# A change to a kernel

A Trainium2 kernel in raw Bass. Each change is traced through the code before it is run; then its result is given, and at the end why.

## The inputs

From the reference program:

~~~python
kernel_name = 'mk_decoder_preln_d2_seqx_r8_0bd736'
~~~

The reference program's inputs, by name, type and shape:

~~~text
x: float32 [16, 256, 128]
ctx_512: float32 [16, 64, 64]
L0_attn_in_proj_w: float32 [512, 128]
L0_attn_conv_w: float32 [256, 1, 4]
L0_attn_conv_b: float32 [256]
L0_attn_x_proj_w: float32 [40, 256]
L0_attn_dt_proj_w: float32 [256, 8]
L0_attn_dt_proj_b: float32 [256]
L0_attn_A_log: float32 [256, 16]
L0_attn_D: float32 [256]
L0_attn_out_proj_w: float32 [128, 256]
L0_attn_gate_w: float32 [8, 128]
L0_attn_w1: float32 [8, 512, 128]
L0_attn_w2: float32 [8, 128, 512]
L0_xattn_Wk: float32 [128, 128]
L0_xattn_bk: float32 [128]
L0_xattn_Wq: float32 [128, 128]
L0_xattn_bq: float32 [128]
L0_xattn_Wv: float32 [128, 128]
L0_xattn_bv: float32 [128]
L0_xattn_Wck: float32 [64, 128]
L0_xattn_bck: float32 [128]
L0_xattn_Wcq: float32 [128, 128]
L0_xattn_bcq: float32 [128]
L0_xattn_Wcv: float32 [64, 128]
L0_xattn_bcv: float32 [128]
L0_xattn_Wp: float32 [128, 128]
L0_xattn_bp: float32 [128]
L0_ffn_clip_x: float32 [1]
L0_ffn_clip_down: float32 [1]
L0_ffn_w_gate: float32 [352, 128]
L0_ffn_w_up: float32 [352, 128]
L0_ffn_w_down: float32 [128, 352]
L1_attn_w_in: float32 [128, 128]
L1_attn_w_out: float32 [128, 128]
L1_attn_w_gate: float32 [128, 128]
L1_attn_b_gate: float32 [128]
L1_attn_log_decay: float32 [64]
L1_attn_frequency: float32 [64]
L1_attn_coupling: float32 [4, 16, 16]
L1_attn_w_mlp1: float32 [512, 128]
L1_attn_b_mlp1: float32 [512]
L1_attn_w_mlp2: float32 [128, 512]
L1_attn_b_mlp2: float32 [128]
L1_attn_ln1_g: float32 [128]
L1_attn_ln1_b: float32 [128]
L1_attn_ln2_g: float32 [128]
L1_attn_ln2_b: float32 [128]
L1_xattn_ln1_g: float32 [128]
L1_xattn_ln1_b: float32 [128]
L1_xattn_ln2_g: float32 [128]
L1_xattn_ln2_b: float32 [128]
L1_xattn_a1_wq: float32 [16, 128, 32]
L1_xattn_a1_wk: float32 [16, 128, 32]
L1_xattn_a1_wv: float32 [16, 128, 32]
L1_xattn_a1_li1_w: float32 [512, 128]
L1_xattn_a1_li1_b: float32 [128]
L1_xattn_a1_lnx_g: float32 [128]
L1_xattn_a1_lnx_b: float32 [128]
L1_xattn_a1_lny_g: float32 [128]
L1_xattn_a1_lny_b: float32 [128]
L1_xattn_a1_ln3_g: float32 [128]
L1_xattn_a1_ln3_b: float32 [128]
L1_xattn_a1_li2_w: float32 [128, 512]
L1_xattn_a1_li2_b: float32 [512]
L1_xattn_a1_li3_w: float32 [512, 128]
L1_xattn_a1_li3_b: float32 [128]
L1_xattn_a2_wq: float32 [16, 128, 32]
L1_xattn_a2_wk: float32 [16, 64, 32]
L1_xattn_a2_wv: float32 [16, 64, 32]
L1_xattn_a2_li1_w: float32 [512, 128]
L1_xattn_a2_li1_b: float32 [128]
L1_xattn_a2_lnx_g: float32 [128]
L1_xattn_a2_lnx_b: float32 [128]
L1_xattn_a2_lny_g: float32 [64]
L1_xattn_a2_lny_b: float32 [64]
L1_xattn_a2_ln3_g: float32 [128]
L1_xattn_a2_ln3_b: float32 [128]
L1_xattn_a2_li2_w: float32 [128, 512]
L1_xattn_a2_li2_b: float32 [512]
L1_xattn_a2_li3_w: float32 [512, 128]
L1_xattn_a2_li3_b: float32 [128]
L1_ffn_Wr: float32 [8, 128]
L1_ffn_W1: float32 [8, 512, 128]
L1_ffn_W2: float32 [8, 128, 256]
~~~

## The kernel

This version passes the check below. Parts that the changes do not touch are left out, as marked.

~~~python
import itertools
import math
from contextlib import ExitStack
import concourse.bass as bass
from concourse import mybir
F32 = mybir.dt.float32
BF16 = mybir.dt.bfloat16
I32 = mybir.dt.int32
U32 = mybir.dt.uint32
ACT = mybir.ActivationFunctionType
ALU = mybir.AluOpType
AX_X = mybir.AxisListType.X
P = 128
NB, L = 16, 256
NT = NB * L // P
# ... lines 16 to 33 left out
class Steps:
# ... lines 35 to 38 left out
    def begin(self, turn):
        if isinstance(turn, int):
            if self.origin is None:
# ... lines 42 to 46 left out
        else:
            if self.origin is None:
# ... lines 49 to 165 left out
def mamba(nc, xres, rt, ident, dram, mtag, store):
# ... lines 167 to 170 left out
    E, T = 8, 8
    LUMPS = NT // T
# ... lines 173 to 177 left out
    with ExitStack() as ctx:
# ... lines 179 to 229 left out
        before = sc.sb("before", [P, P])
# ... lines 231 to 233 left out
        both = sc.sb("both", [P, T, E])
# ... lines 235 to 260 left out
        names = ("weights", "zeroed", "selected", "setup", "step", "h_ready", "xn_ready", "rr_ready", "turned",
# ... lines 262 to 265 left out
                 "consts", "rturned", "rowT_ready", "logits", "lgs_ready", "doubled", "chosen", "split", "shared", "ranked", "slotted",
                 "run_ready", "counted", "route_step")
        S = {n: sc.sem(n) for n in names}
# ... lines 269 to 283 left out
        def routed(t):
            return (t - 6) // 4 if isinstance(t, int) and t in (6, 10, 14) else None
# ... lines 286 to 296 left out
        def _(pool):
# ... lines 298 to 306 left out
                pool.wait_ge(S["means"], 2 if isinstance(t, int) and t == 0 else 4)
                wait(pool, S["xn_ready"], t)
                nc.gpsimd.tensor_tensor(norm.rstd[:], rows(var, t), norm.power[:], ALU.pow).then_inc(norm.rstd_ready, 1)
                pool.wait_ge(norm.rstd_ready, t + 1)
                rstd = norm.rstd[:, :, 0]
                nc.gpsimd.tensor_tensor(shift[:], cols(nmean, t), rstd, ALU.mult).then_inc(S["shifts"], 1)
                st.do(nc.gpsimd.tensor_tensor(ss[:], rows(stat, t)[:, :, 7], rstd, ALU.mult))
                st.do(nc.gpsimd.tensor_tensor(ss[:], ss[:], rstd, ALU.mult))
                st.done(nc.gpsimd.tensor_tensor(rr[:], ss[:], norm.power[:, :, 0], ALU.pow))
                st.hold(spare)
                nc.gpsimd.tensor_scalar(rr[:], rr[:], 1e12 * math.sqrt(C), None, ALU.min).then_inc(S["rr_ready"], 1)
            def split(t, s):
                pool.wait_ge(S["bc_copied"], t + 1)
                pool.wait_ge(S["high_ready"], t + 1)
                wait(pool, S["bc_ready"], (t - 1) * SP)
                st.done(nc.gpsimd.tensor_tensor(bcr[:], bc[:], bc3[s][0:32, :], ALU.subtract))
                st.hold(spare)
                st.done(nc.gpsimd.tensor_copy(bc3[s][32:64, :], bcr[:]))
                st.hold(spare)
                st.do(nc.gpsimd.tensor_copy(bcm[:], bcr[:]))
                nc.gpsimd.tensor_tensor(bc3[s][64:96, :], bcr[:], bcm[:], ALU.subtract).then_inc(S["bc3_ready"], 1)
                pool.wait_ge(S["bc3_ready"], t + 1)
                st.hold(spare)
            def lost_part(t):
                pool.wait_ge(S["kept_part"], 2 * t + 2)
                st.do(nc.gpsimd.tensor_tensor(lost[:], em[:], part[:], ALU.subtract))
                pool.wait_ge(S["mag_ready"], 4 * t + 4)
                nc.gpsimd.tensor_tensor(pos[:], pos[:], lost[:], ALU.add).then_inc(S["pos_ready"], 1)
            def grow(t):
                pool.wait_ge(S["h_ready"], t + 1)
                nc.gpsimd.tensor_tensor(rows(xres, t), rows(xres, t), h[:], ALU.add).then_inc(S["grown"], 1)
            def steps_in(t, s):
                pool.wait_ge(S["lg_ready"], t + 1)
                pool.wait_ge(S["pos_ready"], t + 1)
                wait(pool, S["decayed"], 2 * t)
                nc.gpsimd.tensor_tensor(delta[:], pos[:], lg[:], ALU.add).then_inc(S["delta_ready"], 1)
                pool.wait_ge(S["delta_ready"], t + 1)
                wait(pool, S["bc_used"], (t - 1) * SP + NG)
                nc.gpsimd.tensor_tensor(du[:], delta[:], u[s][:], ALU.mult).then_inc(S["du_ready"], 1)
            def root_out(t):
                pool.wait_ge(S["oss_ready"], t + 1)
                wait(pool, S["x2_ready"], t)
                st.done(nc.gpsimd.tensor_tensor(orr[:], oss[:], norm.power[:, :, 0], ALU.pow))
                st.hold(spare)
                nc.gpsimd.tensor_scalar(orr[:], orr[:], 1e12, math.sqrt(C), ALU.min, ALU.mult).then_inc(S["orr_ready"], 1)
            front(0)
            grow(0)
            split(0, 0)
            lost_part(0)
            steps_in(0, 0)
            exact = dict(allow_small_or_imprecise_dtypes=True)
            pool.iota(col[:], pattern=[[0, T], [1, E]], base=0, channel_multiplier=0, **exact).then_inc(S["consts"], 1)
            pool.iota(first12[:, :, C], pattern=[[1, NT]], base=0, channel_multiplier=NT, **exact).then_inc(S["consts"], 1)
            pool.iota(turn_w[:], pattern=[[0, E], [XW, CAP // XW]], base=0, channel_multiplier=0, **exact).then_inc(S["consts"], 1)
            pool.iota(tile_no[:], pattern=[[1, J], [0, E]], base=0, channel_multiplier=0, **exact).then_inc(S["consts"], 1)
            pool.memset(ones[:], 1.0).then_inc(S["consts"], 1)
            pool.memset(run[:], 0.0).then_inc(S["consts"], 1)
            pool.memset(before[:], 0.0).then_inc(S["consts"], 1)
            pool.wait_ge(S["consts"], 7)
            pool.affine_select(out=before[:], in_=before[:], compare_op=ALU.is_ge, fill=1.0, base=0,
                               pattern=[[-1, P]], channel_multiplier=1).then_inc(S["consts"], 1)
            pool.wait_ge(S["consts"], 8)
            pool.wait_ge(filled, 32 * BLANKS)
            def sets(lump, lo, hi):
                pool.wait_ge(S["doubled"], 2 * lump + 2)
                pool.wait_ge(S["shared"], 2 * lump + 2)
                pool.wait_ge(S["slotted"], lump + 1)
                for i in range(lump * T + lo, lump * T + hi):
                    rt.send(nc, xs, i)
            for t, s, more in batches(pool):
                st.begin(t)
                lot, k = ((t - 7) // 4, (t - 7) % 4) if t >= 7 else (None, 0)
                if more:
                    front(t + 1)
                    grow(t + 1)
                if lot is not None and k < 3:
                    sets(lot, 3 * k, 3 * k + 2)
                if more:
                    split(t + 1, 1 - s)
                    lost_part(t + 1)
# ... lines 387 to 396 stand in the diff
                ac.wait_ge(S["shifts"], t + 1)
                wait(ac, S["grown"], t)
                for g in range(TB):
                    ins = nc.scalar.activation(h[:, g, :], row2(xres, t, g), ACT.Identity, bias=shift[:, g:g + 1],
                                               scale=norm.rstd[:, g, :])
                ins.then_inc(S["h_ready"], 1)
            def unit(t, s):
                ac.wait_ge(S["rr_ready"], t + 1)
                ac.wait_ge(S["h_ready"], t + 1)
                wait(ac, S["turned"], t - 1)
                wait(ac, S["kept"], t - 1)
                for g in range(TB):
                    ins = nc.scalar.activation(xn[s][:, g, :], h[:, g, :], ACT.Copy, scale=rr[:, g:g + 1])
                ins.then_inc(S["xn_ready"], 1)
            def size_out(t):
                ac.wait_ge(S["out_ready"], t + 1)
                wait(ac, S["orr_ready"], t)
                for g in range(TB):
                    ins = nc.scalar.activation(osq[:, g, :], outP[:, g, :], ACT.Square, accum_out=oss[:, g:g + 1])
# ... lines 416 to 421 stand in the diff
            def rows_in(t):
                ac.wait_ge(S["rturned"], t + 1)
                wait(ac, S["logits"], t)
                nc.scalar.activation(rowT[:], rturnP, ACT.Copy).then_inc(S["rowT_ready"], 1)
            def gates_in(t):
                ac.wait_ge(S["logits"], t + 1)
                nc.scalar.activation(rows(lgs, t), gateP, ACT.Copy).then_inc(S["lgs_ready"], 1)
            def shares(lump):
                mine = first12[:, lump * T:lump * T + T, :]
                wait(ac, rt.sent, 16 * 2 * T * lump)
                nc.scalar.activation(second[:, :, 0:C], mine[..., 0:C], ACT.Copy).then_inc(S["doubled"], 1)
                nc.scalar.activation(second[:, :, C], mine[..., C], ACT.Copy, bias=float(CAP)).then_inc(S["doubled"], 1)
                ac.wait_ge(S["split"], lump + 1)
                for k in range(2):
                    nc.scalar.activation(first12[:, lump * T:lump * T + T, C + 1] if k == 0 else second[:, :, C + 1], apart[:], ACT.Sigmoid, scale=1.0 - 2.0 * k
                                         ).then_inc(S["shared"], 1)
            def turn_in(t):
                ac.wait_ge(S["turned"], t + 1)
                wait(ac, S["projected"], 2 * t)
                nc.scalar.activation(xnT[:, TAPS - 1:], turnP, ACT.Copy).then_inc(S["xnT_ready"], 1)
            def front(t, s, done, between=None, turned=None):
                ac.wait_ge(S["projected"], 2 * t + 1)
                wait(ac, S["yT_ready"], t - 1)
                for c in range(2):
                    ins = nc.scalar.activation(u[s][:, c, :], xmP[:, c, :], ACT.Silu, bias=convb[:, c:c + 1])
                ins.then_inc(S["u_ready"], 1)
                if done is not None:
                    size_out(done)
                ac.wait_ge(S["projected"], 2 * t + 2)
                nc.scalar.activation(sres[s][:], resP[:], ACT.Silu).then_inc(S["sres_ready"], 1)
                ac.wait_ge(S["dbl_ready"], t + 1)
                nc.scalar.activation(dtT[:], dblP[0:8, 1, :], ACT.Copy).then_inc(S["dt_copied"], 1)
                wait(ac, S["bc3_ready"], t)
                wait(ac, S["bc_ready"], (t - 1) * SP)
                nc.scalar.activation(bc3[s][0:32, :], dblP[0:32, 0, :], ACT.Copy).then_inc(S["high_ready"], 1)
                nc.scalar.activation(bc[:], dblP[0:32, 0, :], ACT.Copy).then_inc(S["bc_copied"], 1)
                if turned is not None:
                    rows_in(turned)
                if between is not None:
                    decays(between, 1, 13, NS)
            def soft(t):
                ac.wait_ge(S["pre_ready"], t + 1)
                wait(ac, S["delta_ready"], t)
                wait(ac, S["pos_ready"], t)
                for c in range(2):
                    nc.scalar.activation(mag[:, c, :], xmP[:, c, :], ACT.Abs, bias=dtb[:, c:c + 1]
                                         ).then_inc(S["mag_ready"], 1)
                ac.wait_ge(S["mag_ready"], 4 * t + 2)
                nc.scalar.activation(em[:], mag[:], ACT.Exp, scale=-1.0).then_inc(S["em_ready"], 1)
                ac.wait_ge(S["em_ready"], t + 1)
                nc.scalar.activation(part[:], em[:], ACT.Copy, bias=1.0).then_inc(S["kept_part"], 1)
                ac.wait_ge(S["kept_part"], 2 * t + 1)
                nc.scalar.activation(part[:], part[:], ACT.Copy, bias=-1.0).then_inc(S["kept_part"], 1)
                for c in range(2):
                    nc.scalar.activation(pos[:, c, :], xmP[:, c, :], ACT.Relu, bias=dtb[:, c:c + 1]
                                         ).then_inc(S["mag_ready"], 1)
            def logarithm(t):
                wait(ac, S["delta_ready"], t)
                nc.scalar.activation(lg[:], em[:], ACT.Ln, bias=1.0).then_inc(S["lg_ready"], 1)
            def decays(t, c, lo, hi):
                if c == 0:
                    ac.wait_ge(S["delta_ready"], t + 1)
                    if isinstance(t, int) and t == 0:
                        ac.wait_ge(S["setup"], 2)
                        ac.wait_ge(S["zeroed"], 3)
                if lo == 0:
                    wait(ac, S["scanned"], 2 * t + c - 1)
                for n in range(lo, hi):
                    ins = nc.scalar.activation(decay[c][:, n, 1:], delta[:, c, 1:], ACT.Exp, scale=aneg[:, c, n:n + 1])
                if hi == NS:
                    ins.then_inc(S["decayed"], 1)
            norm_in(0)
            unit(0, 0)
            turn_in(0)
            for q in range(3):
                here = slice(32 * q, 32 * q + 32)
                nc.scalar.activation(sel[here], ident[here, here].unsqueeze(2).to_broadcast([32, 32, P]), ACT.Copy
                                     ).then_inc(S["selected"], 1)
            ac.wait_ge(S["weights"], LOADED)
            front(0, 0, None)
# ... lines 502 to 504 left out
            for t, s, more in batches(ac):
# ... lines 506 to 508 left out
                if more:
# ... lines 510 to 520 left out
                    if routed(t) is not None:
                        shares(routed(t))
                else:
                    decays(t, 1, 0, NS)
                    size_out(t - 1)
                    rows_in(t - 2)
                    gates_in(t - 2)
            for t in (NB - 2, NB - 1):
                if t == NB - 1:
                    size_out(t)
                store(t)
                rows_in(t)
                gates_in(t)
            shares(LUMPS - 1)
        @block.tensor
        def _(pe):
            pe.wait_ge(S["zeroed"], 3)
            def spread(t, s, k):
                r = t * SP + k
                wait(pe, S["bc_used"], r - 1)
                if k == 0:
                    pe.wait_ge(S["bc3_ready"], t + 1)
                line = GN * k if k < 2 * NG else GN * (k - NG)
                for n in range(GN):
                    ins = nc.tensor.matmul(bcP[k % 2][:, n, :], sel[:, line + n, :], bc3[s][:], start=True, stop=True)
                ins.then_inc(S["bc_ready"], 1)
            def front_in(t, s):
                pe.wait_ge(S["xn_ready"], t + 1)
                wait(pe, S["sres_ready"], t)
                for g in range(TB):
                    ins = nc.tensor.transpose(turnP[:, g * P:(g + 1) * P], xn[s][:, g, :], ident[:])
                ins.then_inc(S["turned"], 1)
                pe.wait_ge(S["xnT_ready"], t + 1)
                if isinstance(t, int) and t == 0:
                    pe.wait_ge(S["weights"], LOADED)
                    pe.wait_ge(S["taps"], 1)
                wait(pe, S["delta_ready"], t)
                for c in range(2):
                    for k in range(TAPS):
                        ins = nc.tensor.matmul(xmP[:, c, :], wtap[:, k, c * P:(c + 1) * P], xnT[:, k:k + L],
                                               start=(k == 0), stop=(k == TAPS - 1))
                ins.then_inc(S["projected"], 1)
                wait(pe, S["sres_ready"], t)
                for c in range(2):
                    ins = nc.tensor.matmul(resP[:, c, :], win[:, 256 + c * P:256 + (c + 1) * P], xnT[:, TAPS - 1:],
                                           start=True, stop=True)
                ins.then_inc(S["projected"], 1)
            def front_out(t, s, turned):
                pe.wait_ge(S["u_ready"], t + 1)
                for w, m, j in ((xp_dt, 8, 1), (xp_bc, 32, 0)):
                    for c in range(2):
                        ins = nc.tensor.matmul(dblP[0:m, j, :], w[:, c, :], u[s][:, c, :], start=(c == 0), stop=(c == 1))
                ins.then_inc(S["dbl_ready"], 1)
                if turned is not None:
                    turn_rows(turned)
                pe.wait_ge(S["dt_copied"], t + 1)
                pe.wait_ge(S["bc_copied"], t + 1)
                for c in range(2):
                    ins = nc.tensor.matmul(xmP[:, c, :], dtw[:, c * P:(c + 1) * P], dtT[:], start=True, stop=True)
                ins.then_inc(S["pre_ready"], 1)
                if turned is not None:
                    gates(turned)
            def out(t):
                pe.wait_ge(S["yT_ready"], t + 1)
                for g in range(TB):
                    for c in range(2):
                        ins = nc.tensor.matmul(outP[:, g, :], yT[:, c, g * P:(g + 1) * P], wout[:, c, :],
                                               start=False, stop=(g == TB - 1 and c == 1))
                ins.then_inc(S["out_ready"], 1)
            def turn_rows(t):
                pe.wait_ge(S["x2_ready"], t + 1)
                if t < NB - 2:
                    pe.wait_ge(S["oss_ready"], t + 2)
                wait(pe, S["lgs_ready"], t)
                for g in range(TB):
                    ins = nc.tensor.transpose(rturnP[:, g * P:(g + 1) * P], row(first12, t, g)[:, 0:C], ident[:])
                ins.then_inc(S["rturned"], 1)
            def gates(t):
                pe.wait_ge(S["rowT_ready"], t + 1)
                for g in range(TB):
                    ins = nc.tensor.matmul(gateP[:, g, :], rowT[:, g * P:(g + 1) * P], wr[:], start=True, stop=True)
# ... lines 602 to 608 stand in the diff
                for g in range(1, T):
                    nc.tensor.matmul(rankP[:, g:T, :], ones[:], both[:, 0:T - g, :], start=False, stop=False, skip_group_check=True)
                nc.tensor.matmul(rankP, ones[:], run[:].unsqueeze(1).to_broadcast([P, T, E]), start=False, stop=True,
                                 skip_group_check=True).then_inc(S["ranked"], 1)
# ... lines 613 to 620 stand in the diff
            def sums(t, s, c, lo, hi):
                pe.wait_ge(S["bc_used"], t * SP + (1 + c) * NG + (hi + GN - 1) // GN)
                if lo == 0 and c == 0:
                    wait(pe, S["yT_ready"], t)
                if lo == 0:
                    nc.tensor.matmul(ysumP[:, c, :], dd[:, c, :], u[s][:, c, :], start=True, stop=False)
                for n in range(lo, hi):
                    ins = nc.tensor.matmul(ysumP[:, c, :], ident[:], state[s][:, c, n, :], start=False,
                                           stop=(n == NS - 1))
                if hi == NS:
                    ins.then_inc(S["summed"], 1)
            front_in(0, 0)
            front_out(0, 0, None)
            pe.wait_ge(S["selected"], 3)
            pe.wait_ge(S["skips"], 1)
            spread(0, 0, 0)
# ... lines 637 to 644 stand in the diff
                    spread(t, s, 2)
                    spread(t, s, 3)
                if more:
                    front_in(t + 1, 1 - s)
                spread(t, s, 4)
                spread(t, s, 5)
                if not first:
                    out(t - 1)
                if more:
                    front_out(t + 1, 1 - s, t - 2 if t >= 2 else None)
                else:
                    turn_rows(t - 2)
                    gates(t - 2)
                spread(t, s, 6)
                spread(t, s, 7)
                sums(t, s, 0, 0, 2)
                spread(t, s, 8)
# ... lines 662 to 667 stand in the diff
                    spread(t + 1, 1 - s, 0)
                    sums(t, s, 1, 0, 1)
                    spread(t + 1, 1 - s, 1)
                    sums(t, s, 1, 1, 6)
                    spread(t + 1, 1 - s, 2)
                    sums(t, s, 1, 6, 12)
                    spread(t + 1, 1 - s, 3)
                    sums(t, s, 1, 12, NS)
                else:
                    sums(t, s, 1, 0, NS)
            turn_rows(NB - 2)
            gates(NB - 2)
            carry(NB - 1, 1)
            out(NB - 1)
            turn_rows(NB - 1)
            gates(NB - 1)
            ranks(LUMPS - 1)
            pe.wait_ge(S["run_ready"], LUMPS)
            nc.tensor.matmul(gateP[:, 0, :], ones[:], run[:], start=True, stop=True).then_inc(S["counted"], 1)
        @block.vector
        def _(ve):
            st = Steps(ve, S["step"])
            st.begin(0)
            ve.wait_ge(norm.power_ready, 2)
            def stats(lo, hi):
                st.hold(norm.cell)
                for i in range(lo, hi):
                    st.done(nc.vector.bn_stats(stat[:, i, 0:6], xres[:, i, :]))
                st.hold(norm.cell)
                for i in range(lo, hi):
                    st.done(nc.vector.bn_aggr(stat[:, i, 6:8], stat[:, i, 0:6]))
                st.sync()
                nc.vector.tensor_scalar(var[:, lo:hi], stat[:, lo:hi, 7:8], EPS, None, ALU.add).then_inc(S["means"], 1)
                nc.vector.tensor_scalar(nmean[:, lo:hi], stat[:, lo:hi, 6], -1.0, None, ALU.mult).then_inc(S["means"], 1)
            stats(0, TB)
            ve.wait_ge(S["weights"], LOADED)
            for k in range(TAPS):
                ins = nc.vector.tensor_tensor(wtap[:, k, :], win[:, 0:256], conv[:, k, :], ALU.mult)
            ins.then_inc(S["taps"], 1)
            for c in range(2):
                ins = nc.vector.tensor_scalar(dd[:, c, :], ident[:], dskip[:, c:c + 1], None, ALU.mult)
            ins.then_inc(S["skips"], 1)
            stats(TB, NT)
            ve.wait_ge(S["setup"], 1)
            nc.vector.tensor_scalar(aneg[:], aneg[:], -1.0, None, ALU.mult).then_inc(S["setup"], 1)
            def inputs(t, s, g):
                r = t * SP + g
                ve.wait_ge(S["bc_ready"], r + 1)
                if g == 0:
                    ve.wait_ge(S["du_ready"], t + 1)
                for c in range(2):
                    ins = nc.vector.tensor_tensor(state[s][:, c, GN * g:GN * g + GN, :], bcP[g % 2][:],
                                                  du[:, c:c + 1, :].to_broadcast([P, GN, L]), ALU.mult)
                    if c == 0:
                        st.done(ins)
                ins.then_inc(S["bc_used"], 1)
            def scan(t, s, c):
                ve.wait_ge(S["decayed"], 2 * t + c + 1)
                if c == 0:
                    ve.wait_ge(S["bc_used"], t * SP + NG)
                flat = lambda b: b[:].rearrange("p n l -> p (n l)")
                cells = state[s][:, c].rearrange("p n l -> p (n l)")
                nc.vector.tensor_tensor_scan(cells, flat(decay[c]), cells, 0.0, ALU.mult, ALU.add
                                             ).then_inc(S["scanned"], 1)
            def outputs(t, s, c, g):
                k = (1 + c) * NG + g
                ve.wait_ge(S["bc_ready"], t * SP + k + 1)
                if g == 0:
                    ve.wait_ge(S["scanned"], 2 * t + c + 1)
                part = state[s][:, c, GN * g:GN * g + GN, :]
                nc.vector.tensor_tensor(part, part, bcP[k % 2][:], ALU.mult).then_inc(S["bc_used"], 1)
            def gate(t, s):
                ve.wait_ge(S["summed"], 2 * t + 2)
                ve.wait_ge(S["sres_ready"], t + 1)
                wait(ve, S["out_ready"], t)
                nc.vector.tensor_tensor(yT[:], ysumP[:], sres[s][:], ALU.mult).then_inc(S["yT_ready"], 1)
            rst = Steps(ve, S["route_step"])
            def choose(lump):
                ve.wait_ge(S["lgs_ready"], 4 * lump + 4)
                if lump == 0:
                    ve.wait_ge(S["consts"], 8)
                wide = [P, T, E]
                mine = lgs[:, lump * T:lump * T + T, :]
                left = mine
                for k in range(2):
                    rst.do(nc.vector.tensor_reduce(top[:, k], left[:], AX_X, ALU.max))
                    rst.do(nc.vector.tensor_tensor(seek[:], left[:], top[:, k].to_broadcast(wide), ALU.is_lt))
                    rst.do(nc.vector.scalar_tensor_tensor(out=seek[:], in0=seek[:], scalar=float(E), in1=col[:],
                                                          op0=ALU.mult, op1=ALU.add))
                    rst.do(nc.vector.tensor_reduce(which[:, k], seek[:], AX_X, ALU.min))
                    rst.do(nc.vector.tensor_tensor(hot[:, k], col[:], which[:, k].to_broadcast(wide), ALU.is_equal))
                    if k == 0:
                        rst.do(nc.vector.scalar_tensor_tensor(out=rest[:], in0=hot[:, 0], scalar=-BIG, in1=mine,
                                                              op0=ALU.mult, op1=ALU.add))
                        left = rest
                nc.vector.tensor_tensor(both[:], hot[:, 0], hot[:, 1], ALU.add).then_inc(S["chosen"], 1)
                wait(ve, S["shared"], 2 * lump)
                nc.vector.tensor_tensor(apart[:], top[:, 0, :, 0], top[:, 1, :, 0], ALU.subtract).then_inc(S["split"], 1)
            def slots(lump):
                ve.wait_ge(S["ranked"], lump + 1)
                rst.do(nc.vector.tensor_tensor(found[:], hot[:], rankP.unsqueeze(1).to_broadcast([P, 2, T, E]), ALU.mult))
                rst.do(nc.vector.tensor_reduce(at[:], found[:], AX_X, ALU.add))
                nc.vector.scalar_tensor_tensor(out=idx[:, :, lump * T:lump * T + T], in0=which[:, :, :, 0], scalar=float(CAP), in1=at[:],
                                               op0=ALU.mult, op1=ALU.add).then_inc(S["slotted"], 1)
                rst.do(nc.vector.tensor_reduce(sofar[:], both[:].rearrange("p t e -> p e t"), AX_X, ALU.add))
                nc.vector.tensor_tensor(run[:], run[:], sofar[:], ALU.add).then_inc(S["run_ready"], 1)
            for t, s, more in batches(ve):
                st.begin(t)
                first = isinstance(t, int) and t == 0
                inputs(t, s, 0)
                if routed(t) is not None:
# ... lines 779 to 786 stand in the diff
                scan(t, s, 0)
                for g in range(NG):
                    outputs(t, s, 0, g)
# ... lines 790 to 795 stand in the diff
            ve.wait_ge(S["counted"], 1)
            deep = [P, J, E]
            rst.do(nc.vector.tensor_tensor(full[:], gateP[:, 0, :].unsqueeze(2).to_broadcast([P, E, CAP // XW]), turn_w[:], ALU.is_gt))
            rst.do(nc.vector.tensor_reduce(count[:], full[:], AX_X, ALU.add))
            rst.do(nc.vector.tensor_tensor_scan(ends[:], ones[:, 0:E], count[:], 0.0, ALU.mult, ALU.add))
            rst.do(nc.vector.tensor_tensor(past, tile_no[:], ends[:].unsqueeze(1).to_broadcast(deep), ALU.is_ge))
            rst.do(nc.vector.tensor_reduce(owner[:], past, AX_X, ALU.add))
            rst.do(nc.vector.tensor_tensor(past, past, count[:].unsqueeze(1).to_broadcast(deep), ALU.mult))
            rst.do(nc.vector.tensor_reduce(skipped[:], past, AX_X, ALU.add))
            rst.do(nc.vector.tensor_tensor(place[:], tile_no[:, :, 0], skipped[:], ALU.subtract))
            rst.do(nc.vector.tensor_scalar(place[:], place[:], float(XW), None, ALU.mult))
            rst.do(nc.vector.scalar_tensor_tensor(out=place[:], in0=owner[:], scalar=float(CAP), in1=place[:],
                                                  op0=ALU.mult, op1=ALU.add))
            rst.do(nc.vector.tensor_scalar(owner[:], owner[:], float(E - 1), None, ALU.min))
            nc.vector.tensor_copy(map_row[:], place[:]).then_inc(rt.map_ready, 1)
            nc.vector.tensor_copy(map_own[:], owner[:]).then_inc(rt.map_ready, 1)
def stage1(nc, xres, ident, dram):
    with ExitStack() as ctx:
        rt = Routed(Scope(nc, ctx, "m1r_"), ring=8)
        mamba(nc, xres, rt, ident, dram, "m1_", dram["m1_store"])
        sparse(nc, xres, ident, dram, "m1_", False, dram["m1_store"], rt=rt)
def mlp(nc, xres, ident, dram, tag, src, dst):
    G = 4
    N = NT // G
    W = G * P
    H = 4
    with ExitStack() as ctx:
        sc = Scope(nc, ctx, tag)
        w1 = sc.sb("w1", [P, H, P])
        b1 = sc.sb("b1", [P, H])
        w2 = sc.sb("w2", [P, H, C])
        b2 = sc.sb("b2", [P, C])
        ln = sc.sb("ln", [P, 2])
        norm = Norm(sc, "n_", G)
        xn = [sc.sb(f"xn{s}", [P, G, C]) for s in range(2)]
        seen = sc.sb("seen", [P, 1])
        xT = [sc.sb(f"xT{s}", [P, W]) for s in range(2)]
        act = [sc.sb(f"act{s}", [P, H, W]) for s in range(2)]
        turnP = sc.ps("turnP", [P, W])
        outP = [sc.ps(f"outP{s}", [P, G, C]) for s in range(2)]
        hidP = [sc.ps(f"hidP{s}", [P, W]) for s in range(4)]
        names = ("front_loaded", "loaded", "step", "tail_step", "xn_ready", "turned", "xT_ready", "hidden", "acted", "out", "out_used")
        S = {n: sc.sem(n) for n in names}
        block = ctx.enter_context(nc.Block())
        def row(buf, t, g):
            i = t * G + g
            return buf[:, i, :] if isinstance(i, int) else buf[:, bass.ds(i, 1), :]
        def rows(buf, t):
            return buf[:, G * t:G * t + G, :] if isinstance(t, int) else buf[:, bass.ds(t * G, G), :]
        def groups(eng):
            for j in turns(eng, N // 2, last=1):
                for s in range(2):
                    yield 2 * j + s, s
        def first(t):
            return isinstance(t, int) and t == 0
        def within(t, d):
            return not isinstance(t, int) or t + d < N
        @block.sync
        def _(sp):
            load_all(sp, S["front_loaded"], [(ln[:], dram[tag + "ln"]), (w1[:], dram[tag + "w1"])])
            load_all(sp, S["loaded"], [(b1[:], dram[tag + "b1"]), (w2[:], dram[tag + "w2"]),
                                       (b2[:], dram[tag + "b2"].to_broadcast([P, C]))])
        @block.gpsimd
        def _(pool):
            norm.setup(pool)
            for t in turns(pool, N):
                norm.root(nc, pool, t)
        @block.scalar
        def _(ac):
            def turn_in(t, s):
                ac.wait_ge(S["turned"], t + 1)
                wait(ac, S["hidden"], (t - 1) * H)
                nc.scalar.activation(xT[s][:], turnP[:], ACT.Identity, scale=ln[:, 0:1], bias=ln[:, 1:2]
                                     ).then_inc(S["xT_ready"], 1)
            ac.wait_ge(S["front_loaded"], 32)
            turn_in(0, 0)
            ac.wait_ge(S["loaded"], 48)
            for t, s in groups(ac):
                if within(t, 1):
                    turn_in(t + 1, 1 - s)
# ... lines 876 to 940 left out
def mlp_route(nc, xres, ident, dram, tag, mtag, src, rt, store):
# ... lines 942 to 951 left out
    with ExitStack() as ctx:
# ... lines 953 to 968 left out
        before = sc.sb("before", [P, P])
# ... lines 970 to 975 left out
        both = sc.sb("both", [P, G, E])
# ... lines 977 to 994 left out
        names = ("front_loaded", "loaded", "consts", "step", "xn_ready", "turned", "xT_ready", "hidden", "acted", "out", "out_used",
                 "normed", "rturned", "rowT_ready", "doubled", "logits", "chosen", "split", "shared", "ranked", "slotted", "run_ready", "counted")
        S = {n: sc.sem(n) for n in names}
# ... lines 998 to 1008 left out
        def _(pool):
# ... lines 1010 to 1027 left out
            for t in range(N + 4):
# ... lines 1029 to 1032 left out
                if of(t, 4):
# ... lines 1034 to 1036 left out
                    pool.wait_ge(S["slotted"], r + 1)
# ... lines 1038 to 1071 left out
        def _(pe):
# ... lines 1073 to 1104 left out
            def ranks(r):
                pe.wait_ge(S["chosen"], r + 1)
                wait(pe, S["run_ready"], r)
                nc.tensor.matmul(gateP[:, 1], before[:], both[:], start=True, stop=False, skip_group_check=True)
                for g in range(1, G):
                    nc.tensor.matmul(gateP[:, 1, g:G, :], ones[:], both[:, 0:G - g, :], start=False, stop=False, skip_group_check=True)
                nc.tensor.matmul(gateP[:, 1], ones[:], run[:].unsqueeze(1).to_broadcast([P, G, E]), start=False, stop=True,
                                 skip_group_check=True).then_inc(S["ranked"], 1)
# ... lines 1113 to 1115 left out
            for t in range(N + 4):
# ... lines 1117 to 1120 left out
                if of(t, 4):
                    ranks(t - 4)
# ... lines 1123 to 1131 left out
        def _(ve):
# ... lines 1133 to 1165 left out
            def slots(r):
                ve.wait_ge(S["ranked"], r + 1)
                st.do(nc.vector.tensor_tensor(found[:], hot[:], gateP[:, 1].unsqueeze(1).to_broadcast([P, 2, G, E]), ALU.mult))
                st.do(nc.vector.tensor_reduce(at[:], found[:], AX_X, ALU.add))
                nc.vector.scalar_tensor_tensor(out=idx[:, :, r * G:r * G + G], in0=which[:, :, :, 0], scalar=float(CAP), in1=at[:],
                                               op0=ALU.mult, op1=ALU.add).then_inc(S["slotted"], 1)
                st.do(nc.vector.tensor_reduce(part[:], both[:].rearrange("p g e -> p e g"), AX_X, ALU.add))
                nc.vector.tensor_tensor(run[:], run[:], part[:], ALU.add).then_inc(S["run_ready"], 1)
# ... lines 1174 to 1179 left out
            for t in range(N + 4):
                if of(t, 4):
                    slots(t - 4)
# ... lines 1183 to 1216 left out
class Prepare:
# ... lines 1218 to 1234 left out
    def step(self, ve, st, b, k):
        nc, last = self.nc, k == self.norms
        if k > 0:
# ... lines 1238 to 1240 left out
            if self.affine and k == self.norms - 1:
# ... lines 1242 to 1246 left out
                if self.add_to is not None:
# ... lines 1248 to 1254 left out
def attend_self(nc, ident, dram, tag, hat, base, dst, kind, D, ln, bias, src, affine=None, twice=False):
# ... lines 1256 to 1266 left out
    with ExitStack() as ctx:
# ... lines 1268 to 1306 left out
        S = {n: sc.sem(n) for n in names}
# ... lines 1308 to 1400 left out
        def _(ac):
# ... lines 1402 to 1412 left out
            def take(n, b, s):
# ... lines 1414 to 1423 left out
                elif n in ("Q0", "Q1"):
# ... lines 1425 to 1432 left out
                elif n in ("K0", "K1"):
# ... lines 1434 to 1441 left out
                elif WIDE:
# ... lines 1443 to 1462 left out
            def o_take(t, c):
# ... lines 1464 to 1467 left out
                elif c == 3:
# ... lines 1469 to 1484 left out
        def _(pe):
# ... lines 1486 to 1489 left out
            def make(n, b, s):
# ... lines 1491 to 1505 left out
                elif n in ("Q0", "Q1"):
                    for c in range(2):
                        ins = nc.tensor.matmul(itemP[:, c * L:c * L + L], wq[:, 2 * int(n[1]) + c, :], xqT[:], start=True, stop=True)
                elif n in ("K0", "K1"):
                    for c in range(2):
                        ins = nc.tensor.matmul(itemP[:, c * L:c * L + L], wk[:, 2 * int(n[1]) + c, :], xkT[:], start=True, stop=True)
                elif n in ("V0", "V1"):
# ... lines 1513 to 1515 left out
                elif n in ("R0", "R1"):
# ... lines 1517 to 1558 left out
            def pv(t, s, quad):
# ... lines 1560 to 1564 left out
                elif quad == 0:
# ... lines 1566 to 1680 left out
def attend_cross(nc, ident, dram, tag, hat, base, dst, D, ln, bias, ctx_ln, affine=None, add_to=None):
# ... lines 1682 to 1690 left out
    with ExitStack() as ctx:
# ... lines 1692 to 1735 left out
        S = {n: sc.sem(n) for n in names}
# ... lines 1737 to 1777 left out
        def _(pool):
# ... lines 1779 to 1837 left out
            for t, s in batches(pool):
# ... lines 1839 to 1850 left out
                elif t == NB - 2:
# ... lines 1852 to 1854 left out
        def _(ac):
# ... lines 1856 to 1865 left out
            def take(n, b, s):
# ... lines 1867 to 1875 left out
                elif n in ("Q0", "Q1"):
# ... lines 1877 to 1882 left out
                elif n == "K":
# ... lines 1884 to 1910 left out
            def o_take(t, s, u):
# ... lines 1912 to 1915 left out
                elif u == 3:
# ... lines 1917 to 1935 left out
        def _(pe):
# ... lines 1937 to 1944 left out
            def make(n, b, s):
# ... lines 1946 to 1955 left out
                elif n in ("Q0", "Q1"):
                    for i, c in enumerate((2 * int(n[1]), 2 * int(n[1]) + 1) if WIDE else (0,)):
                        ins = nc.tensor.matmul(itemB[:, i * L:i * L + L], wq[:, c, :], xqT[:], start=True, stop=True)
                elif n == "K":
# ... lines 1960 to 1962 left out
                elif n == "V":
                    pe.wait_ge(S["y_ready"], b + 1)
                    ins = nc.tensor.matmul(itemA[:, 0:OC], y[s][:].rearrange("p a k -> p (a k)"), wv[:], start=True, stop=True)
                elif n in ("R0", "R1"):
# ... lines 1967 to 1996 left out
            def pv(t, s, u):
# ... lines 1998 to 2003 left out
                elif u == 0:
# ... lines 2005 to 2130 left out
    I = 352
# ... lines 2132 to 2178 left out
        S = {n: sc.sem(n) for n in names}
# ... lines 2180 to 2436 left out
        S = {n: sc.sem(n) for n in names}
# ... lines 2438 to 2790 left out
def sparse(nc, xres, ident, dram, tag, glu, store, src=None, rt=None, final=None):
# ... lines 2792 to 2802 left out
    with ExitStack() as ctx:
# ... lines 2804 to 2807 left out
        norm = Norm(sc, "n_", G) if src is None and rt is None else None
# ... lines 2809 to 2812 left out
            before = sc.sb("before", [P, P])
# ... lines 2814 to 2822 left out
            both = sc.sb("both", [P, NT, E])
# ... lines 2824 to 2854 left out
        names = ("weights", "consts", "step", "tail_step", "normed", "turned", "xnT_ready", "logits", "doubled", "apart", "exped",
                 "shares", "chosen", "ranked", "idx_ready", "map_ready", "sent", "xT_turned", "xT_ready", "hidden",
                 "gated", "acted", "summed", "scaled", "added", "stored")
        S = {n: sc.sem(n) for n in names}
# ... lines 2859 to 2875 left out
        def _(sp):
# ... lines 2877 to 2902 left out
            if final is not None:
# ... lines 2904 to 2954 left out
        def _(ve):
            st = Steps(ve, S["step"])
            def front(t):
                if src is None:
# ... lines 2959 to 2964 left out
            def route():
# ... lines 2966 to 2984 left out
                ve.wait_ge(S["ranked"], 1)
# ... lines 2986 to 3089 left out
        def route(pe):
# ... lines 3091 to 3106 left out
            nc.tensor.matmul(gateP[:, 1], ones[:], both[:], start=True, stop=True).then_inc(S["ranked"], 1)
# ... lines 3108 to 3202 left out
def kernel(**inputs):
# ... lines 3204 to 3206 left out
    laid = lay_out({k: np.asarray(v) for k, v in inputs.items() if NEEDED is None or k in NEEDED}, np)
# ... lines 3208 to 3217 left out
~~~

## The check

Each version is built for the chip and then run in the instruction-level simulator with its race detector on. The run must end, and the outputs must be finite and agree with the reference within bounds. A version can fail by a data race, a semaphore race, a deadlock, NaN or inf, wrong values, a read of memory that it has not written, or a refusal by the build. The simulator fills memory that was never written with NaN and refuses most reads of bytes that still belong to an earlier tile.

## Change 1, to the kernel above

~~~diff
--- before.py
+++ after.py
@@ -387,10 +387,11 @@
                     steps_in(t + 1, 1 - s)
                 if not (isinstance(t, int) and t == 0):
                     root_out(t - 1)
-                if lot is not None and k < 2:
+                if t == NB - 1:
+                    sets(lot, 2, T)
+                elif lot is not None and k < 2:
                     sets(lot, 3 * k + 2, 3 * k + 3)
             root_out(NB - 1)
-            sets(LUMPS - 2, 3, T)
         @block.scalar
         def _(ac):
             def norm_in(t):
@@ -416,6 +417,8 @@
                 ins.then_inc(S["oss_ready"], 1)
             def store(t):
                 ac.wait_ge(S["orr_ready"], t + 1)
+                if routed(t + 1) is not None:
+                    ac.wait_ge(S["ranked"], routed(t + 1) + 1)
                 for g in range(TB):
                     ins = nc.scalar.activation(row2(first12, t, g)[:, 0:C], outP[:, g, :], ACT.Copy, scale=orr[:, g:g + 1])
                 ins.then_inc(S["x2_ready"], 1)
@@ -602,7 +605,7 @@
                 ins.then_inc(S["logits"], 1)
             def ranks(lump):
                 pe.wait_ge(S["chosen"], lump + 1)
-                pe.wait_ge(S["lgs_ready"], 4 * lump + 4)
+                pe.wait_ge(S["lgs_ready"], min(4 * lump + 5, NB))
                 pe.wait_ge(S["x2_ready"], min(4 * lump + 5, NB))
                 wait(pe, S["run_ready"], lump)
                 nc.tensor.matmul(rankP, before[:], both[:], start=True, stop=False, skip_group_check=True)
@@ -613,8 +616,8 @@
             def carry(t, s):
                 wait(pe, S["x2_ready"], t)
                 wait(pe, S["lgs_ready"], t if t == NB - 1 else t - 1)
-                if routed(t + 1) is not None:
-                    pe.wait_ge(S["slotted"], routed(t + 1) + 1)
+                if routed(t) is not None:
+                    pe.wait_ge(S["slotted"], routed(t) + 1)
                 for g in range(TB):
                     ins = nc.tensor.matmul(outP[:, g, :], ident[:], xn[s][:, g, :], start=(g == 0), stop=False)
                 ins.then_inc(S["kept"], 1)
@@ -637,8 +640,6 @@
             spread(0, 0, 1)
             for t, s, more in batches(pe):
                 first = isinstance(t, int) and t == 0
-                if routed(t) is not None:
-                    ranks(routed(t))
                 if not first:
                     carry(t - 1, 1 - s)
                 if first:
@@ -662,6 +663,8 @@
                 sums(t, s, 0, 2, 4)
                 spread(t, s, 9)
                 sums(t, s, 0, 4, NS)
+                if routed(t) is not None:
+                    ranks(routed(t))
                 spread(t, s, 10)
                 spread(t, s, 11)
                 if more:
@@ -779,8 +782,6 @@
                     choose(routed(t))
                 inputs(t, s, 1)
                 inputs(t, s, 2)
-                if routed(t) is not None:
-                    slots(routed(t))
                 inputs(t, s, 3)
                 if not first:
                     gate(t - 1, 1 - s)
@@ -790,6 +791,8 @@
                 scan(t, s, 1)
                 for g in range(NG):
                     outputs(t, s, 1, g)
+                if routed(t) is not None:
+                    slots(routed(t))
             gate(NB - 1, 1)
             choose(LUMPS - 1)
             slots(LUMPS - 1)
~~~

### Trace

1. Hunks in order.
   - Pool: at t = 15, `sets(lot, 2, T)` replaces `sets(lot, 2, 3)` and the trailing `sets(LUMPS - 2, 3, T)`.
   - Scalar `store`: new wait on `ranked`.
   - PE `ranks`: `lgs_ready` threshold goes from 4·lump+4 to min(4·lump+5, 16).
   - PE `carry`: the `slotted` wait uses `routed(t)` instead of `routed(t + 1)`.
   - PE loop: `ranks` moves from the top of the turn to after `sums(t, s, 0, 4, NS)`.
   - Vector loop: `slots` moves from after `inputs(t, s, 2)` to the end of the turn.

2. Pool sends. NB = 16, NT = 32, T = 8, LUMPS = 4. At t = 15, lot = 2 and k = 0. `sets(lot, 3 * k, 3 * k + 2)` sends tiles 0–1, and the new line sends 2–7. The old pair sent 2 and then 3–7. At t = 11, 12, 13 the untouched branches give 0–2, 3–5 and 6–7. No tile is lost or doubled. `root_out(15)` now follows these sends. They wait for `doubled` 6, `shared` 6 and `slotted` 3, which the first `sets` of that turn already needed. `rt.send` is left out, but the same six sends happen without `orr_ready` 16 being one of the printed waits.

3. Which bank holds `rankP`? Its declaration is left out. The kept waits tie it to the `outP` bank: `carry` waits for `slotted` before writing `outP`, and `ranks` waits for `x2_ready`. `turn_rows` waits for `oss_ready`, so `rturnP` looks like a neighbour of `outP` too. The trace takes one shared bank.

4. PE turn 6, lump 0. `carry(5)` opens `outP`, `out(5)` closes it, `front_out(7, ., 4)` runs `turn_rows(4)` and `gates(4)`, then `ranks(0)`. Does its `start=True` break an accumulation? Per the Trainium skill's PSUM page the flag clears bits over the bank and leaves data. `out(5)` has already issued its last matmul, and matmuls complete in order. The `outP` values survive if the bytes are disjoint.

5. Could `ranks(0)` write while Scalar reads the bank? `size_out(5)` reads `outP`, but `turn_rows(4)` waited for `oss_ready` 6, which is `size_out(5)`. `rows_in(4)` and `gates_in(4)` precede `lgs_ready` 5, now required. `store(4)` gives `x2_ready` 5. `store(5)` has `routed(6) = 0` and waits for `ranked` 1. At t = 14 the same sums give `oss_ready` 14, `lgs_ready` 13 and `x2_ready` 13, with `store(13)` waiting for `ranked` 3. All PE-against-Scalar pairs are ordered.

6. Is `rankP` overwritten before `slots` reads it? The next PE writer of the bank is `carry(6)` in turn 7, where `routed(6) + 1` = 1 is awaited on `slotted`. Turn 15 has `carry(14)` waiting for `slotted` 3. That closes the overwrite.

7. Deadlock? `ranks(0)` needs `chosen` 1 (Vector, early in turn 6), `store(4)` and `gates_in(4)`. The Scalar call of `store(5)` is left out. The epilogue runs `store(14)` after turn 15, and the last turn reads rows of 13, so `store(t - 2)` belongs to turn t. `store(5)` then follows `gates_in(4)`. Vector reaches `slots(0)` after all outputs of turn 6; these need spreads 10 and 11, whose PE waits are on earlier `bc_used`. PE's later `spread(7, ., 2)` needs Vector's turn 7, after `slots(0)`, which needs only `ranked`. Pool's `sets(0, 0, 2)` in turn 7 waits for `slotted` 1; turn 6's `du` came from Pool turn 5. No cycle appears.

8. Reuse of `both`, `hot`, `run`. `choose(1)` is in turn 10, after `slots(0)`, which waited for `ranked` 1. `ranks(1)` waits for `run_ready` 1. The last lump is unchanged apart from `lgs_ready` 16, supplied by `gates_in(15)`; `carry(15)` has `routed(15)` None, and `slots(2)` finished before `carry(14)`.

9. Remaining pair: `slots(0)` on Vector reads `rankP` after `ranked` 1, and `store(5)` on Scalar reads `outP` after the same count. Nothing printed orders them. The PSUM page says reads against reads in one bank and quadrant collide on silicon. This stays open as a hardware hazard. As a race between accesses it has two readers and no writer, so no value depends on order in the simulator unless it models read collisions.

10. Could `rankP` lie on the bytes of `outP`? The old schedule would have allowed it, since `outP` was dead then; `store(5)` would now read ranks. The raised `lgs_ready` count fits a place in the `rturnP`/`gateP` half, but the declaring line is unseen.

11. Weighing: counts, sends and waits agree. The riskiest new access is the `ranks(0)` write beside live `outP`, closed by `ac.wait_ge(S["ranked"], routed(t + 1) + 1)` and the `oss_ready` wait. The residual risks are the read-read bank conflict of step 9, then the aliasing of step 10. The forecast is a pass, with a bank conflict as the main alternative.

Verdict before the run: it passes the check (chance of passing: 66 in 100).

### Result

The version failed with a data race.

~~~text
PsumBankConflict: PSUM bank conflict (core 0): DVE READ(s1_endsP) and the earlier Activation READ(s1_endsP) both use PSUM bank 4, partitions 0-31, and nothing orders them: the earlier instruction is Activation instruction #434 and engine DVE is only synchronized with Activation instructions through #411.
Prior Instruction I-1739 : ACT Activation out=[dt.float32@m1r_first_set+1430:[[4160, 128], [1, 128]]] in=[dt.float32@s1_endsP_set+384:[[512, 128], [1, 128]], 0, dt.float32@s1_orr_set+1:[[2, 128], [1, 1]], 0] func=ActivationFunctionType.Copy  update:S[s1_x2_ready]++1
Current Instruction I-5278 : DVE TensorTensor wait:S[s1_ranked]>=1 out=[dt.float32@s1_conv_set+256:[[1024, 128], [1, 128]]] in=[dt.float32@s1_conv_set+128:[[1024, 128], [1, 128]], dt.float32@s1_endsP_set:[[512, 128], [0, 2], [1, 64]]] op=AluOpType.mult  update:S[s1_route_step]++1
~~~

## Trying a fix

Step 9 found this pair: Activation #434, offset 1430 = 11·130, is `store(5)`, g = 1; I-5278 is the `found` read in `slots(0)`. Both wait only for `ranked` 1 in bank 4. `store` must wait for `slotted`, as `carry` does.

~~~diff
--- before.py
+++ after.py
@@ -419,5 +419,5 @@
                 ac.wait_ge(S["orr_ready"], t + 1)
                 if routed(t + 1) is not None:
-                    ac.wait_ge(S["ranked"], routed(t + 1) + 1)
+                    ac.wait_ge(S["slotted"], routed(t + 1) + 1)
                 for g in range(TB):
                     ins = nc.scalar.activation(row2(first12, t, g)[:, 0:C], outP[:, g, :], ACT.Copy, scale=orr[:, g:g + 1])
~~~

`slotted` 1 follows the `found` read, so `store(5)` reads bank 4 afterwards, and it implies `ranked` 1. The risk is a deadlock, as `slots(0)` needs `decayed` 14. `orr_ready` 6 already follows `steps_in(7)`, hence `logarithm(7)` and likely the `decays(6, 1, 13, NS)` inside `front(7)`; PE spreads 10 and 11 do not need `store(5)`. Lumps 1 and 2 repeat this. A hidden second conflict is the lesser risk. Chance of passing: 87 in 100.

The patched version passed the check.

The run confirms that the new wait cures the fault and closes no cycle; the patched version was not run on a chip. "Both wait only for `ranked` 1" is not exact: `store(5)` also waits for `orr_ready` 6. The patch gives up the overlap of `store(5)` with the rest of `slots(0)` up to `slotted`. A wait in `slots` for `x2_ready`, at min(4·lump + 6, NB), is another place, untested. The place of `decays(6, 1, 13, NS)` was a guess that the argument did not need: `steps_in(7)` has the printed `wait(pool, S["decayed"], 2 * t)`, which is `decayed` 14, and it comes before `root_out(5)` on Pool, so `orr_ready` 6 already follows the count that `slots(0)` needs.

## Why change 1 failed

The rule is on the Trainium skill's PSUM page: two engines on one bank and quadrant collide, reads against reads included, and ScalarE and VectorE reads raised the error on 20 of 20 executes. A chip is harmed whenever the two overlap. Before the change `carry(5)` waited for `slotted` 1 before it opened `outP`, so `out(5)`, `root_out(5)` and `store(5)` all followed the `rankP` read.

The trace in hindsight. Step 9 found the exact pair and wrote "Nothing printed orders them", then set it aside as "two readers and no writer, so no value depends on order". The page it cited says that colliding reads mostly return wrong data. The step allowed that the simulator might model read collisions, but the forecast of a pass leaned on the unchecked guess that it does not. The printed `ac.wait_ge(S["ranked"], routed(t + 1) + 1)` beside `ve.wait_ge(S["ranked"], lump + 1)` was enough.

Step 11 then named the `ranked` wait, with the `oss_ready` wait, as closing the riskiest access. It closes only PE's write against `store`; the riskier pair was the two reads.

Step 10's fault is absent on the message's offsets: `rankP` takes columns 0 to 63 and the g = 1 half of `outP` starts at 384, hence g = 0 likely at 256. Step 3's shared bank is confirmed. The send counts in step 2 recount correctly, and the waits in steps 5 and 6 held in the patched version. Step 8 has a harmless slip: it lists `lgs_ready` 16 as a change for the last lump, but the old threshold 4·3 + 4 was already 16.

To carry over. When a move makes two PSUM results in one bank live together, check their readers on different engines against each other too: two waits on the same producer count order neither reader against the other, and reads of one bank and quadrant by two engines are a fault when nothing orders them.
